# A change to a kernel

A Trainium2 kernel in raw Bass. Each change is traced through the code before it is run; then its result is given, and at the end why.

## The inputs

From the reference program:

~~~python
kernel_name = 'mk_conv_preact_d4_conv_nchw16_r2_c6fa05'
~~~

The reference program's inputs, by name, type and shape:

~~~text
x: float32 [8, 16, 112, 112]
L0_conv_w_qkv: float32 [48, 16]
L0_conv_w_proj: float32 [16, 16]
L0_conv_b_proj: float32 [16]
L0_conv_rel_pos_h: float32 [7, 1]
L0_conv_rel_pos_w: float32 [7, 1]
L1_conv_weight: float32 [16, 144]
L2_conv_W: float32 [4, 4, 48, 48, 3, 3]
L2_conv_b: float32 [4, 4, 48]
L3_conv_weight_int8: float32 [16, 16, 3, 3]
L3_conv_scale_weight: float32 [16]
L3_conv_bias: float32 [16]
~~~

## The kernel

This version passes the check below. Parts that the changes do not touch are left out, as marked.

~~~python
import numpy as np
import concourse.bass as bass
from concourse import mybir
from contextlib import ExitStack
FP32 = mybir.dt.float32
BF16 = mybir.dt.bfloat16
ALU = mybir.AluOpType
ACT = mybir.ActivationFunctionType
AX = mybir.AxisListType
B, CH, H, W = 8, 16, 112, 112
PW = 4
WPX = PW * PW
BLK = 7
BROWS = H // BLK
BP = BLK * CH
WROWS = BROWS // PW
CHUNK = PW * W
NWIN = W // PW
SUBS = 4
SW = NWIN // SUBS
G = H // 2
HG = G // 2
XP = W + 2
EPS = 1e-5
COLS, ROWS = 4, 4
PARTS = {"C": 4, "I": 4}
CONV_BANKS = 4
RIGHT, UP, DOWN = 0, 1, 2
def cell_outs(col, row):
    if col == COLS - 1:
        return [RIGHT] if row == ROWS - 1 else [DOWN]
    return {0: [RIGHT, DOWN], ROWS - 1: [RIGHT, UP]}.get(row, [RIGHT, UP, DOWN])
def cell_inputs(col, row):
    if col == 0:
        return [], [0]
    return [0, 1], ([2] if 0 < row < ROWS - 1 else [])
CELLS = [(c, r) for c in range(COLS) for r in range(ROWS)]
SLOTS = 4
def x_step(n_out):
    return {3: 2, 2: 2, 1: 4}[n_out]
def period(n_out):
    return {3: 4, 2: 2, 1: 4}[n_out]
def turns(n_out):
    return {3: 3, 2: 1, 1: 1}[n_out]
def strip_rows(n_out):
    return {3: 14, 2: 8, 1: 14}[n_out]
def slot_place(n_out, turn, slot):
    x, which = divmod(turn + slot, n_out)
    return turn + x, which
def passes(n_out, pair, single):
    xs = x_step(n_out)
    got = [("pair", x) for x in range(-1, xs + 1)] if pair else []
    return got + ([("single", x) for x in range(-1, xs + 1, 2)] if single else [])
def n_outs(n):
    return len(cell_outs(*CELLS[n])) if n >= 0 else 1
def w_width(n):
    return 32 * x_step(n_outs(n)) * n_outs(n)
def cell_passes(n):
    col, row = CELLS[n]
    return passes(len(cell_outs(col, row)), *cell_inputs(col, row))
W_SIZES = [len(cell_passes(n)) * w_width(n) for n in range(len(CELLS))]
W_FIRST = np.cumsum([0] + W_SIZES).tolist()
CONV1_PASSES = passes(1, [], [0])
def out_place(col, row, out):
    if out == RIGHT:
        return (row, 0)
    if out == UP:
        return (row - 1, 1)
    return (3, 1) if row == 2 and col > 0 else ("C", 0)
CONV1_CELL = 14
STRIPS = []
for _n, (_c, _r) in enumerate(CELLS):
    STRIPS += [(_n, g, q) for g in range(0, G, strip_rows(n_outs(_n))) for q in range(turns(n_outs(_n)))]
NS = len(STRIPS)
N1 = G // strip_rows(1)
LAST = len(CELLS) - 1
CELL_END = [1 + max(k for k, x in enumerate(STRIPS) if x[0] == n) for n in range(len(CELLS))]
CELL_START = [0] + CELL_END[:-1]
VEC_FIRST, VEC_LAST = 0, 3
VEC_START, VEC_END = CELL_START[VEC_FIRST], CELL_END[VEC_LAST]
NV = VEC_END - VEC_START
ADDED_BASE = 4
def bank_of(k):
    return (k - CELL_START[LAST] if k >= CELL_START[LAST] else k) % CONV_BANKS
def bank_before(k):
    earlier = [j for j in range(k) if bank_of(j) == bank_of(k)]
    return earlier[-1] if earlier else None
def strip_time():
    t, out = 0, []
    for s, g, q in STRIPS:
        if (s, g, q) == (CONV1_CELL, 0, 0):
            t += len(CONV1_PASSES) * G * W // 4
        out.append(t)
        t += len(cell_passes(s)) * strip_rows(n_outs(s)) * W // period(n_outs(s))
    return out, t
STRIP_T, IMAGE_T = strip_time()
NSUB = WROWS * SUBS
SUB0, SUB_DT = 0.185, 0.0315
def side_table(rows):
    rows = sorted(rows)
    table, k = [], 0
    for t in STRIP_T:
        upto = [r for r in rows if r[0] * IMAGE_T <= t]
        table.append(rows[k:len(upto)])
        k = len(upto)
    return table, rows[k:], rows
def _at(k):
    return STRIP_T[k] / IMAGE_T
def _sub_t(j):
    return SUB0 + SUB_DT * j
PE_SIDE, PE_REST, PE_ALL = side_table(
    [(_at(CELL_START[2] + 1), 0, "mean0", 0), (_at(CELL_START[2] + 3), 0, "var0", 0)]
    + [(_sub_t(SUBS * k) - 0.036, 1, "qkv", k) for k in range(WROWS)]
    + [(_sub_t(SUBS * k + SUBS - 1) + 0.068, 2, "proj", k) for k in range(WROWS)]
    + [(0.75, 3, "mean1", 0), (0.76, 3, "var1", 0)])
ACT_SIDE, ACT_REST, ACT_ALL = side_table(
    [(_sub_t(SUBS * k) - 0.058, 0, "norm", k) for k in range(WROWS)]
    + [(_sub_t(SUBS * k) - 0.028, 1, "qkv", k) for k in range(WROWS)]
    + [(_sub_t(j), 2, "exp", j) for j in range(NSUB)])
def conv_block(nc, x, wqkv, wproj, bproj, rel_bias, w1, wc, bc, w3, sw3, b3, g_blk, g_pair, g_own, out):
    ctx = ExitStack()
    with ctx:
        def sb(name, shape, dt=FP32):
            return ctx.enter_context(nc.sbuf_tensor(name, shape, dt))
        def sem(name):
            return ctx.enter_context(nc.semaphore(name))
        x1_dram = nc.dram_tensor("x1_scratch", [CH, H, W], FP32, kind="Internal").ap()
        x3_dram = nc.dram_tensor("x3_scratch", [B, 2 * CH, G * W], FP32, kind="Internal").ap()
        prm_dram = nc.dram_tensor("prm_scratch", [3, B * 2 * CH], FP32, kind="Internal").ap()
        P = [sb(f"pair{r}", [128, G, XP]) for r in range(ROWS)]
        C = sb("single", [128, G, XP])
        XR = sb("stream", [64, G, W])
        X2, X1 = XR[0:32], XR[32:64]
        w_conv = [sb(f"w_cells{k}", [128, max(W_SIZES)]) for k in range(2)]
        w_c1 = sb("w_conv1", [128, len(CONV1_PASSES) * 128])
        b_cell = sb("b_cells", [128, 3 * len(CELLS)])
        wq_sb = sb("w_qkv_sb", [BP, 3, BP])
        wp_sb = sb("w_proj_sb", [BP, BP])
        bp_sb = sb("b_proj_sb", [BP, 1])
        relb = sb("rel_bias_sb", [BP, WPX * WPX])
        gb = sb("g_blk_sb", [BP, BP])
# ... lines 142 to 145 left out
        X = sb("x_block", [BP, BROWS * W])
        QKV = sb("qkv", [BP, 2, 3, CHUNK])
        E = sb("scores", [BP, 2, SW, WPX * WPX])
        mx = sb("score_max", [BP, SW * WPX])
        den = sb("softmax_sum", [BP, SW * WPX])
        num = sb("weighted_sum", [BP, SW * WPX])
        att = sb("att", [BP, 2, CHUNK])
        st0 = sb("stats0", [BP, WROWS, 6])
        st2 = sb("stats2", [64, 4 * N1, 6])
        mv0 = sb("meanvar0", [BP, 2])
        mv1 = sb("meanvar1", [BP, 2])
        mv2 = sb("meanvar2", [64, 2])
        cur3 = sb("meanvar3", [32, 4])
        all3 = sb("meanvar3_all", [32, 4, B])
        nm0 = sb("norm0", [BP, 4])
        nm1 = sb("norm1", [64, 4])
        nm2 = sb("norm2", [64, 4])
        nm3 = sb("norm3", [32, 4, B])
        dev1 = sb("deviation1", [BP, 1])
        ext = sb("extremes", [32, 2, B])
        prmF = sb("prm_last", [128, 2, 2])
        scF = sb("scale_last", [128, 8])
        swF = sb("sw_last", [128, 2])
        conv_bank = [ctx.enter_context(nc.psum_tensor(f"conv_bank{k}", [128, 512], FP32))
                     for k in range(CONV_BANKS)]
        side_ps = ctx.enter_context(nc.psum_tensor("side_banks", [128, 3, 512], FP32))
        stat_ps = ctx.enter_context(nc.psum_tensor("stat_bank", [128, 512], FP32))
        relw = E[:, 0, 0, :]
        flat = [t[:].rearrange("p g x -> p (g x)") for t in (*P, C)]
        XF = [flat[t][:, 0:G * W] for t in range(2)]
        VF = flat[2]
        Q = [flat[3].bitcast(BF16)[:, t * G * XP:(t + 1) * G * XP].rearrange("p (g x) -> p g x", g=G)
             for t in range(2)]
        QH = [flat[4].bitcast(BF16)[:, t * G * XP:(t + 1) * G * XP].rearrange("p (g x) -> p g x", g=G)
              for t in range(2)]
        w3f = w_conv[0][:, 0:6 * 128]
        w3b = w_conv[1][:].bitcast(BF16)[:, 0:6 * 128]
        amaxF = w_conv[1][:, 6 * 128:6 * 128 + B * 32]
        consts_in = sem("consts_in")
        zeroed = sem("zeroed")
        half_set = sem("half_set")
        relb_ready = sem("relb_ready")
        x_in = sem("x_in")
        x1_stored = sem("x1_stored")
        x1_in = sem("x1_in")
# ... lines 191 to 201 left out
        sp_held = sem("sp_held")
        norm_sems = [{n: sem(f"{n}{k}") for n in ("meanvar_ready", "mean_done", "spread_ready",
                                                  "var_done", "base_ready", "rstd_done", "norm_ready")}
                     for k in range(4)]
        xn_ready = sem("xn_ready")
        qkv_done = sem("qkv_done")
        qkv_ready = sem("qkv_ready")
        scores_ready = sem("scores_ready")
        exp_done = sem("exp_done")
        att_ready = sem("att_ready")
        proj_done = sem("proj_done")
        x1_ready = sem("x1_ready")
# ... lines 214 to 251 left out
        def part_rows(key, h):
            size = G // len(halo[key])
            return h * size, (h + 1) * size
        def halo_dmas(key, h):
            at_edge = h in (0, len(halo[key]) - 1)
            return {"C": 5, "I": 5 + 2 * at_edge, 0: 2 + at_edge}.get(key[0], 2)
        def halo_value(i, key, batch, h):
            return (i * n_batches[key] + (batch + 1)) * halo_dmas(key, h) * 16
        def tensor_of(key):
            return {"C": C, "I": P[0]}.get(key[0]) or P[key[0]]
        def wait_relu(eng, i, k):
            eng.wait_ge(relu_done, i * NS + k + 1)
            if VEC_START <= k < VEC_END:
                if eng is nc.sync:
                    eng.sem_inc(sp_held, 1)
                eng.wait_ge(vec_relu_done, i * NV + k - VEC_START + 1)
        def wait_strip(eng, i, k):
            n, g, turn = STRIPS[k]
            eng.wait_ge(conv_done, i * NS + k - turn + turns(n_outs(n)))
            for key, batch in reads[n] if n < LAST and turn == 0 else []:
                if tensor_of(key) in [tensor_of(filled[n, o][0]) for o in cell_outs(*CELLS[n])]:
                    for h in range(1, len(halo[key])):
                        if g <= part_rows(key, h)[0] - 1 < g + strip_rows(n_outs(n)):
                            eng.wait_ge(halo[key][h], halo_value(i, key, batch, h))
        def slot_operands(k, slot):
            n, g, turn = STRIPS[k]
            outs, ng = cell_outs(*CELLS[n]), strip_rows(n_outs(n))
            x, which = slot_place(len(outs), turn, slot)
            at = slice(32 * slot, 32 * slot + 32)
            src = conv_bank[bank_of(k)][at, 0:ng * W // period(len(outs))].rearrange("p (g j) -> p g j", g=ng)
            if n == LAST:
                dst = src
            else:
                key = filled[n, outs[which]][0]
                dst = pixels(tensor_of(key), 32 * key[1], 32 * key[1] + 32, g, n, x)
            b = 3 * n + outs[which]
            return dst, src, b_cell[at, b:b + 1]
        def pixels(T, lo, hi, g, s, x):
            step = period(n_outs(s))
            return T[lo:hi, g:g + strip_rows(n_outs(s)), 1 + x:1 + x + W - step + 1:step]
        block = ctx.enter_context(nc.Block())
        @block.sync
        def _(sp):
            def load_x(i):
                for k in range(BLK):
                    sp.dma_start(X[k * CH:(k + 1) * CH, :].rearrange("c (r w) -> c r w", w=W),
                                 x[i, :, k * BROWS:(k + 1) * BROWS, :]).then_inc(x_in, 16)
            def store_x1(i):
                sp.wait_ge(x1_ready, (i + 1) * WROWS)
                if not (isinstance(i, int) and i == 0):
                    sp.wait_ge(x1_in, i * 2 * 16)
                for k in range(BLK):
                    sp.dma_start(x1_dram[:, k * BROWS:(k + 1) * BROWS, :],
                                 X[k * CH:(k + 1) * CH, :].rearrange("c (r w) -> c r w", w=W)
                                 ).then_inc(x1_stored, 16)
            def fetch_x1(i):
                if not (isinstance(i, int) and i == 0):
                    sp.wait_ge(moved, i)
                sp.wait_ge(x1_stored, (i + 1) * BLK * 16)
                for r in range(2):
                    sp.dma_start(X1[r * CH:(r + 1) * CH],
                                 x1_dram.rearrange("c (g r) w -> c g r w", r=2)[:, :, r, :]
                                 ).then_inc(x1_in, 16)
            def send_halos(key, h):
                T = tensor_of(key)
# ... lines 317 to 321 left out
                if key[0] not in ("C", "I"):
                    at = 64 + own
                    sp.dma_start(T[at:at + 16, top:hi, :], T[own + 16:own + 32, top - 1:hi - 1, :]).then_inc(s, 16)
                    sp.dma_start(T[at + 16:at + 32, lo:bot, :], T[own:own + 16, lo + 1:bot + 1, :]).then_inc(s, 16)
                    if key[0] == 0:
                        at += edge_p
                        sp.dma_start(T[at:at + 16, edge_g, :], zero_row[:]).then_inc(s, 16)
                    return
                sp.dma_start(T[32:48, top:hi, :], T[16:32, top - 1:hi - 1, :]).then_inc(s, 16)
                sp.dma_start(T[48:64, lo:bot, :], T[0:16, lo + 1:bot + 1, :]).then_inc(s, 16)
                sp.dma_start(T[64:96, lo:hi, 0:XP - 1], T[0:32, lo:hi, 1:XP]).then_inc(s, 16)
                sp.dma_start(T[96:112, top:hi, 0:XP - 1], T[16:32, top - 1:hi - 1, 1:XP]).then_inc(s, 16)
                sp.dma_start(T[112:128, lo:bot, 0:XP - 1], T[0:16, lo + 1:bot + 1, 1:XP]).then_inc(s, 16)
                if key[0] == "I" and edge_g is not None:
                    for at in (32 + edge_p, 96 + edge_p):
                        sp.dma_start(T[at:at + 16, edge_g, :], zero_row[:]).then_inc(s, 16)
            def load_w(n):
                sp.dma_start(w_conv[n % 2][:, 0:W_SIZES[n]], wc[:, W_FIRST[n]:W_FIRST[n + 1]]).then_inc(w_in[n % 2], 16)
            def input_halos(i, s):
                for h in range(4):
                    sp.wait_ge(c_ready, i * 8 + 4 * (s + 1) + h + 1)
                    send_halos(("I", 0), h)
            def main(i, side):
                if side is not None:
                    load_x(side)
                for n, (col, row) in enumerate(CELLS):
                    for quarter in range(4 if n < LAST else 0):
                        keys = [filled[n, o][0] for o in reversed(cell_outs(col, row))]
                        keys = [k for k in keys if len(halo[k]) == 4 or quarter % 2]
                        if keys:
                            rows = min((quarter + 1) * G // 4 + 1, G)
                            strips = -(-rows // strip_rows(n_outs(n))) * turns(n_outs(n))
                            wait_relu(sp, i, CELL_START[n] + strips - 1)
                        for key in keys:
                            send_halos(key, quarter * len(halo[key]) // 4)
# ... lines 357 to 362 left out
                    if n + 2 < len(CELLS) or side is not None:
                        sp.wait_ge(conv_done, i * NS + CELL_END[n])
                        load_w((n + 2) % len(CELLS))
                    if n == CONV1_CELL and side is not None:
# ... lines 367 to 400 left out
            for t in range(2):
                for h in range(2):
                    sp.wait_ge(q_ready, t * N1 + (HG // 14 + 1 if h == 0 else N1))
                    lo, hi = h * HG, (h + 1) * HG
                    top, bot = max(lo, 1), min(hi, G - 1)
# ... lines 406 to 422 left out
        def _(pool):
            pool.memset(minus_half[:], -0.5).then_inc(half_set, 1)
            pool.wait_ge(half_set, 1)
            def clear(ap, counted, n):
                if n:
                    pool.wait_ge(counted, n)
                pool.memset(ap, 0.0).then_inc(counted, 1)
                return n + 1
# ... lines 431 to 437 left out
            pool.wait_ge(zeroed, n)
            def rstd(i, k, nm, n):
                p = nm.shape[0]
                s = norm_sems[k]
                pool.wait_ge(s["base_ready"], i + 1)
                nc.gpsimd.tensor_tensor(nm[:, 2], nm[:, 1], minus_half[0:p, 0:n],
                                        ALU.pow).then_inc(s["rstd_done"], 1)
# ... lines 445 to 461 left out
        def _(act):
            def side_step(i, kind, k):
                if kind == "norm":
                    act.wait_ge(norm_sems[0]["norm_ready"], i + 1)
                    act.wait_ge(qkv_done, i * WROWS + k)
                    act.wait_ge(proj_done, i * WROWS + max(k - 1, 0))
                    nc.scalar.activation(att[:, k % 2], X[:, k * CHUNK:(k + 1) * CHUNK], ACT.Identity,
                                         bias=nm0[:, 3:4], scale=nm0[:, 2:3]).then_inc(xn_ready, 1)
                elif kind == "qkv":
                    act.wait_ge(qkv_done, i * WROWS + k + 1)
                    act.wait_ge(att_ready, i * NSUB + SUBS * max(k - 1, 0))
                    nc.scalar.activation(QKV[:, k % 2], side_ps[0:BP, :, 0:CHUNK], ACT.Copy
                                         ).then_inc(qkv_ready, 1)
                else:
                    act.wait_ge(scores_ready, i * NSUB + k + 1)
                    nc.scalar.activation(E[:, k % 2], E[:, k % 2], ACT.Exp).then_inc(exp_done, 1)
            def conv_input(i, s, parts=(0, 1, 2, 3)):
                k, nm = (1, nm1) if s < 0 else (2, nm2)
                if 0 in parts:
                    act.wait_ge(norm_sems[k]["norm_ready"], i + 1)
                    if s < 0:
                        act.wait_ge(x1_in, (i + 1) * 32)
                edges = [0, *(q * G // 4 + 1 for q in (1, 2, 3)), G]
                for lo, hi in [(edges[q], edges[q + 1]) for q in parts]:
                    nc.scalar.activation(P[0][0:32, lo:hi, 1:W + 1], X1[:, lo:hi, :], ACT.Identity,
                                         bias=nm[32:64, 3:4], scale=nm[32:64, 2:3]).then_inc(c_ready, 1)
            def main(i, side):
                for k, (n, g, turn) in enumerate(STRIPS):
# ... lines 490 to 496 left out
                    wait_strip(act, i, k)
                    for slot in range(SLOTS // 2 if VEC_START <= k < VEC_END else SLOTS):
                        dst, src, bias = slot_operands(k, slot)
                        done = nc.scalar.activation(dst, src, ACT.Relu, bias=bias)
# ... lines 501 to 507 left out
            with act.Fori(0, B - 1) as b:
                main(b, b + 1)
            main(B - 1, None)
            act.wait_ge(scales_ready, 1)
            for t in range(2):
                act.wait_ge(xf_in[t], 16)
                for c in range(N1):
                    if t:
                        act.wait_ge(q_ready, c + 1)
                    nc.scalar.activation(VF[:, c * 14 * W:(c + 1) * 14 * W], XF[t][:, c * 14 * W:(c + 1) * 14 * W],
                                         ACT.Identity, bias=scF[:, 4 + t:5 + t], scale=scF[:, 2 + t:3 + t]
                                         ).then_inc(v_ready, 1)
            for s in range(28):
                act.wait_ge(conv3_done, s + 1)
                ps = conv_bank[s % CONV_BANKS][:, 0:4 * W]
                nc.scalar.activation(ps, ps, ACT.Identity, bias=swF[:, 1:2], scale=scF[:, 6:7]).then_inc(scaled, 1)
        @block.tensor
        def _(pe):
            def mean_step(i, k, mv, gmat, p, n=1):
                s = norm_sems[k]
                pe.wait_ge(s["meanvar_ready"], i + 1)
                nc.tensor.matmul(stat_ps[0:p, 0:n], gmat, mv[:, 0:n], start=True, stop=True).then_inc(s["mean_done"], 1)
            def var_step(i, k, mv, gmat, p, n=1):
                s = norm_sems[k]
                pe.wait_ge(s["spread_ready"], i + 1)
                nc.tensor.matmul(stat_ps[0:p, 0:2 * n], gmat, mv[:, 0:2 * n], start=True, stop=True
                                 ).then_inc(s["var_done"], 1)
            def side_step(i, kind, k):
                if kind == "mean0":
                    mean_step(i, 0, mv0, gb[:], BP)
                elif kind == "var0":
                    var_step(i, 0, mv0, gb[:], BP)
                elif kind == "mean1":
                    mean_step(i, 1, mv1, gb[:], BP)
                elif kind == "var1":
                    var_step(i, 1, mv1, gp[:], 64)
                elif kind == "qkv":
                    pe.wait_ge(xn_ready, i * WROWS + k + 1)
                    pe.wait_ge(qkv_ready, i * WROWS + k)
                    pe.wait_ge(x1_ready, i * WROWS + max(k - 1, 0))
                    rhs = att[:, k % 2, :].rearrange("p (i w j) -> p w i j", i=PW, j=PW)
                    for o in range(3):
                        done = nc.tensor.matmul(side_ps[0:BP, o, 0:CHUNK], wq_sb[:, o, :], rhs, start=True, stop=True)
                    done.then_inc(qkv_done, 1)
                else:
                    pe.wait_ge(att_ready, i * NSUB + SUBS * (k + 1))
                    pe.wait_ge(qkv_ready, i * WROWS + min(k + 2, WROWS))
                    rhs = att[:, k % 2, :].rearrange("p (w i j) -> p i w j", i=PW, j=PW)
                    nc.tensor.matmul(side_ps[0:BP, 0, 0:CHUNK], wp_sb[:], rhs, start=True, stop=True
                                     ).then_inc(proj_done, 1)
            def conv_strip(s, g, turn, ps, T_of, w):
                todo = CONV1_PASSES if s < 0 else cell_passes(s)
                for q, (kind, x) in enumerate(todo):
                    m = q * w_width(s) + 32 * turn
                    rhs = pixels(T_of(kind), 0, 128, g, s, turn + x)
                    done = nc.tensor.matmul(ps[:, 0:strip_rows(n_outs(s)) * W // period(n_outs(s))],
                                            w[:, m:m + 32 * SLOTS], rhs, start=q == 0, stop=q == len(todo) - 1)
                return done
            def wait_rows(i, s, g):
                ng = strip_rows(n_outs(s))
                for key, batch in reads[s]:
                    for h in range(len(halo[key])):
                        if g <= part_rows(key, h)[0] < g + ng:
                            pe.wait_ge(halo[key][h], halo_value(i, key, batch, h))
            def conv1(i):
                pe.wait_ge(x1_ready, (i + 1) * WROWS)
                for n in range(N1):
                    wait_rows(i, -1, 14 * n)
                    if n >= 3:
                        pe.wait_ge(added1, i * N1 + n - 2)
                    conv_strip(-1, 14 * n, 0, side_ps[:, n % 3, :], lambda kind: P[0], w_c1).then_inc(conv1_done, 1)
            def norm2(i):
                mean_step(i, 2, mv2[32:64], go[32:64, :], 64)
                var_step(i, 2, mv2[32:64], go[32:64, :], 64)
            def main(i, side):
                for k, (s, g, turn) in enumerate(STRIPS):
                    if side is not None:
                        for _, _, kind, j in PE_SIDE[k]:
                            side_step(side, kind, j)
                        if k == CELL_START[CONV1_CELL]:
                            conv1(side)
                        if k == CELL_END[CONV1_CELL] - 1:
                            norm2(side)
                    if turn == 0:
                        wait_rows(i, s, g)
                    if k == CELL_START[s]:
                        pe.wait_ge(w_in[s % 2], (i * 8 + s // 2 + 1) * 16)
                    if k >= CONV_BANKS:
                        wait_relu(pe, i, bank_before(k))
                    else:
                        pe.wait_ge(added, ADDED_BASE + i * N1 - N1 + k + 1)
                    conv_strip(s, g, turn, conv_bank[bank_of(k)],
                               lambda kind: P[0] if s == 0 else C if kind == "single" else P[CELLS[s][1]],
                               w_conv[s % 2]).then_inc(conv_done, 1)
            pe.wait_ge(consts_in, N_CONST * 16)
            for _, _, kind, j in PE_ALL:
                side_step(0, kind, j)
            pe.wait_ge(zeroed, N_ZERO)
            conv1(0)
            norm2(0)
# ... lines 608 to 612 left out
            var_step(0, 3, flat3, go[0:32, :], 64, B)
            pe.wait_ge(w3_ready, 1)
            pe.wait_ge(q_zeroed, N_QZERO)
            pe.wait_ge(added, ADDED_BASE + B * N1)
            for s in range(28):
                t, g = s // 14, 4 * (s % 14)
                if g % HG == 0:
                    pe.wait_ge(q_halo[t][g // HG], 8 * 16)
                if s >= CONV_BANKS:
                    pe.wait_ge(summed, s - CONV_BANKS + 1)
                for q in range(6):
                    T, dx = (Q, QH)[q // 3][t], q % 3
                    done = nc.tensor.matmul(conv_bank[s % CONV_BANKS][:, 0:4 * W], w3b[:, q * 128:(q + 1) * 128],
                                            T[:, g:g + 4, dx:dx + W], start=q == 0, stop=q == 5)
                done.then_inc(conv3_done, 1)
        @block.vector
        def _(dve):
            class Chain:
                def __init__(self, s, per_image):
                    self.s, self.per, self.n, self.i = s, per_image, 0, 0
                def start(self, i):
                    self.i, self.n = i, 0
                def inc(self, ins):
                    self.n += 1
                    return ins.then_inc(self.s, 1)
                def wait(self):
                    dve.wait_ge(self.s, self.i * self.per + self.n)
                def hold(self):
                    self.wait()
                    dve.sem_inc(held, 1)
                def end(self):
                    assert self.n == self.per, self.n
            side = Chain(side_chain, SIDE_CHAIN)
            main_ = Chain(main_chain, MAIN_CHAIN)
            last = Chain(last_chain, 0)
            def norm(i, k, ch, mv, dev, nm, n=1, base=0):
                s = norm_sems[k]
                p, po = mv.shape[0], nm.shape[0]
                dve.wait_ge(s["mean_done"], i + 1)
                ch.inc(nc.vector.tensor_tensor(dev, mv[:, 0:n], stat_ps[base:base + p, 0:n], ALU.subtract))
                ch.wait()
                ch.inc(nc.vector.tensor_tensor(dev, dev, dev, ALU.mult))
                ch.wait()
                nc.vector.tensor_tensor(mv[:, n:2 * n], mv[:, n:2 * n], dev, ALU.add).then_inc(s["spread_ready"], 1)
                dve.wait_ge(s["var_done"], i + 1)
                ch.inc(nc.vector.tensor_copy(nm[:, 0:n], stat_ps[0:po, 0:n]))
                nc.vector.tensor_scalar(nm[:, n:2 * n], stat_ps[0:po, n:2 * n], EPS, None, ALU.add
                                        ).then_inc(s["base_ready"], 1)
                dve.wait_ge(s["rstd_done"], i + 1)
                ch.wait()
                nc.vector.scalar_tensor_tensor(nm[:, 3 * n:4 * n], nm[:, 0:n], -1.0, nm[:, 2 * n:3 * n],
                                               ALU.mult, ALU.mult).then_inc(s["norm_ready"], 1)
            def block_stats(i, k, mv, ch):
                for c in range(WROWS):
                    ch.inc(nc.vector.bn_stats(st0[:, c, :], X[:, c * CHUNK:(c + 1) * CHUNK]))
                ch.hold()
                nc.vector.bn_aggr(mv[:], st0[:].rearrange("p c k -> p (c k)")).then_inc(norm_sems[k]["meanvar_ready"], 1)
            def scores(i, j):
                k, s = divmod(j, SUBS)
                if s == 0:
                    dve.wait_ge(qkv_ready, i * WROWS + k + 1)
                lo, hi = s * SW * WPX, (s + 1) * SW * WPX
                shape = [BP, SW, WPX, WPX]
                q = QKV[:, k % 2, 0, lo:hi].rearrange("p (w a) -> p w a", a=WPX).unsqueeze(3).to_broadcast(shape)
                key = QKV[:, k % 2, 1, lo:hi].rearrange("p (w a) -> p w a", a=WPX).unsqueeze(2).to_broadcast(shape)
                e = E[:, j % 2]
                e4 = e.rearrange("p w (a b) -> p w a b", a=WPX)
                side.inc(nc.vector.tensor_tensor(e4, q, key, ALU.mult))
                side.wait()
                side.inc(nc.vector.tensor_tensor(e, e, relb[:].unsqueeze(1).to_broadcast([BP, SW, WPX * WPX]), ALU.add))
                side.wait()
                ea = e.rearrange("p w (a b) -> p (w a) b", a=WPX)
                dve.wait_ge(scores_ready, i * NSUB + j)
                side.inc(nc.vector.tensor_reduce(mx[:], ea, AX.X, ALU.max))
                side.wait()
                nc.vector.tensor_tensor(ea, ea, mx[:].unsqueeze(2).to_broadcast([BP, SW * WPX, WPX]), ALU.subtract
                                        ).then_inc(scores_ready, 1)
            def weigh(i, j):
                k, s = divmod(j, SUBS)
                lo, hi = s * SW * WPX, (s + 1) * SW * WPX
                e = E[:, j % 2]
                ea = e.rearrange("p w (a b) -> p (w a) b", a=WPX)
                e4 = e.rearrange("p w (a b) -> p w a b", a=WPX)
                v = QKV[:, k % 2, 2, lo:hi].rearrange("p (w a) -> p w a", a=WPX).unsqueeze(2).to_broadcast([BP, SW, WPX, WPX])
                dve.wait_ge(att_ready, i * NSUB + j)
                dve.wait_ge(exp_done, i * NSUB + j + 1)
                side.inc(nc.vector.tensor_reduce(den[:], ea, AX.X, ALU.add))
                side.wait()
                side.inc(nc.vector.tensor_tensor(e4, e4, v, ALU.mult))
                side.inc(nc.vector.reciprocal(den[:], den[:]))
                side.wait()
                side.inc(nc.vector.tensor_reduce(num[:], ea, AX.X, ALU.add))
                if s == 0:
                    dve.wait_ge(proj_done, i * WROWS + max(k - 1, 0))
                side.wait()
                nc.vector.tensor_tensor(att[:, k % 2, lo:hi], num[:], den[:], ALU.mult).then_inc(att_ready, 1)
            def residual(i, k):
                dve.wait_ge(proj_done, i * WROWS + k + 1)
                xc = X[:, k * CHUNK:(k + 1) * CHUNK]
                nc.vector.scalar_tensor_tensor(xc, side_ps[0:BP, 0, 0:CHUNK], bp_sb[:, 0:1], xc, ALU.add, ALU.add
                                               ).then_inc(x1_ready, 1)
            def add_strip(ps, xv, g, done_sem):
                for xo in range(4):
                    src = ps[32 * xo:32 * xo + 32, 0:14 * W // 4].rearrange("p (g j) -> p g j", g=14)
                    done = nc.vector.tensor_tensor(xv[:, g:g + 14, xo:W:4], src, xv[:, g:g + 14, xo:W:4], ALU.add)
                done.then_inc(done_sem, 1)
            def stream_stats(ch, xv, st, n):
                rows = xv.rearrange("p g w -> p (g w)")
                size = 14 * W // 4
                for c in range(4):
                    lo = (4 * n + c) * size
                    ch.inc(nc.vector.bn_stats(st[:, 4 * n + c, :], rows[:, lo:lo + size]))
            def empty_banks(i, first, last):
                for k in range(CELL_START[first], CELL_END[last]):
                    wait_strip(dve, i, k)
                    for slot in range(SLOTS // 2, SLOTS):
                        dst, src, bias = slot_operands(k, slot)
                        done = nc.vector.tensor_scalar(dst, src, bias, 0.0, ALU.add, ALU.max)
                    done.then_inc(vec_relu_done, 1)
            def attention(i, main_image=None, finished=None):
                side.start(i)
                dve.wait_ge(x_in, (i + 1) * BLK * 16)
                block_stats(i, 0, mv0, side)
                if main_image is not None:
                    empty_banks(main_image, VEC_FIRST, 1)
                norm(i, 0, side, mv0, nm0[:, 3:4], nm0)
                if main_image is not None:
                    empty_banks(main_image, 2, VEC_LAST)
                if finished is not None:
                    finish(finished)
                    move_stream(finished)
                scores(i, 0)
                for j in range(NSUB):
                    if j + 1 < NSUB:
                        scores(i, j + 1)
                    weigh(i, j)
                    if j >= SUBS and j % SUBS == 1:
                        residual(i, j // SUBS - 1)
                residual(i, WROWS - 1)
                dve.wait_ge(x1_ready, (i + 1) * WROWS)
                block_stats(i, 1, mv1, side)
                norm(i, 1, side, mv1, dev1[:], nm1)
                dve.wait_ge(x1_in, (i + 1) * 32)
                for n in range(N1):
                    dve.wait_ge(conv1_done, i * N1 + n + 1)
                    add_strip(side_ps[:, n % 3, :], X1, 14 * n, added1)
                    dve.wait_ge(added1, i * N1 + n + 1)
                    stream_stats(side, X1, st2[32:64], n)
                side.hold()
                nc.vector.bn_aggr(mv2[32:64], st2[32:64].rearrange("p c k -> p (c k)")
                                  ).then_inc(norm_sems[2]["meanvar_ready"], 1)
                norm(i, 2, side, mv2[32:64], nm2[32:64, 3:4], nm2[:], base=32)
                side.end()
            def finish(i):
                main_.start(i)
                for n in range(N1):
                    dve.wait_ge(added, ADDED_BASE + i * N1 + n + 1)
                    stream_stats(main_, X2, st2[0:32], n)
                main_.hold()
                main_.inc(nc.vector.bn_aggr(cur3[:, 0:2], st2[0:32].rearrange("p c k -> p (c k)")))
                rows = X2.rearrange("p g w -> p (g w)")
                main_.inc(nc.vector.tensor_reduce(cur3[:, 2:3], rows, AX.X, ALU.max))
                main_.inc(nc.vector.tensor_reduce(cur3[:, 3:4], rows, AX.X, ALU.min))
                main_.wait()
                main_.inc(nc.vector.tensor_copy(all3[:, :, bass.ds(i, 1)], cur3[:].unsqueeze(2)))
                main_.end()
            def move_stream(i):
                dve.wait_ge(x3_stored, (i + 1) * 16)
                nc.vector.tensor_copy(X2, X1).then_inc(moved, 1)
            def main(i, side_image, finished):
                if side_image is not None:
                    attention(side_image, i, finished)
                else:
                    empty_banks(i, VEC_FIRST, VEC_LAST)
                    finish(finished)
                    move_stream(finished)
                dve.wait_ge(moved, i + 1)
                for n in range(N1):
                    k = CELL_START[LAST] + n
                    dve.wait_ge(relu_done, i * NS + k + 1)
                    add_strip(conv_bank[bank_of(k)], X2, 14 * n, added)
            dve.sem_inc(added, ADDED_BASE)
            dve.wait_ge(consts_in, N_CONST * 16)
            nc.vector.tensor_tensor(relb[:], relb[:], relw, ALU.add).then_inc(relb_ready, 1)
            dve.wait_ge(relb_ready, 1)
            attention(0)
            nc.vector.tensor_copy(X2, X1).then_inc(moved, 1)
            main(0, 1, None)
            with dve.Fori(1, B - 1) as b:
                main(b, b + 1, b - 1)
            main(B - 1, None, B - 2)
            finish(B - 1)
            dve.wait_ge(main_chain, B * MAIN_CHAIN)
            last.start(0)
            f3 = all3[:].rearrange("p k b -> p (k b)")
            n3 = nm3[:].rearrange("p k b -> p (k b)")
            nc.vector.tensor_copy(nm3[:, 0, :], all3[:, 0, :]).then_inc(norm_sems[3]["meanvar_ready"], 1)
            norm(0, 3, last, f3[:, 0:2 * B], ext[:, 1, :], n3, B)
            dve.wait_ge(norm_sems[3]["norm_ready"], 1)
            rstd3, shift3 = nm3[:, 2, :], nm3[:, 3, :]
            for k in range(2):
                last.inc(nc.vector.tensor_tensor(ext[:, k, :], all3[:, 2 + k, :], rstd3, ALU.mult))
            last.wait()
            for k in range(2):
                last.inc(nc.vector.tensor_tensor(ext[:, k, :], ext[:, k, :], shift3, ALU.add))
            last.wait()
            nc.vector.scalar_tensor_tensor(ext[:, 0, :], ext[:, 1, :], -1.0, ext[:, 0, :], ALU.mult, ALU.max
                                           ).then_inc(amax_ready, 1)
            dve.wait_ge(w3_in, 16)
# ... lines 822 to 824 left out
            last.inc(nc.vector.tensor_reduce(scF[:, 0:1], amaxF, AX.X, ALU.max))
            last.wait()
            last.inc(nc.vector.tensor_scalar(scF[:, 0:1], scF[:, 0:1], 2.0 ** -7, None, ALU.mult))
            last.wait()
            last.inc(nc.vector.reciprocal(scF[:, 1:2], scF[:, 0:1]))
            last.inc(nc.vector.tensor_tensor(scF[:, 6:7], scF[:, 0:1], swF[:, 0:1], ALU.mult))
            last.wait()
            last.inc(nc.vector.tensor_scalar(scF[:, 2:4], prmF[:, 0, :], scF[:, 1:2], None, ALU.mult))
            last.inc(nc.vector.tensor_scalar(scF[:, 4:6], prmF[:, 1, :], scF[:, 1:2], None, ALU.mult))
            last.wait()
            nc.vector.tensor_copy(scF[:, 7:8], scF[:, 6:7]).then_inc(scales_ready, 1)
            dve.wait_ge(q_zeroed, N_QZERO)
            for t in range(2):
                for c in range(N1):
                    v = VF[:, c * 14 * W:(c + 1) * 14 * W]
                    dve.wait_ge(v_ready, t * N1 + c + 1)
                    last.inc(nc.vector.tensor_scalar(v, v, 127.0, -127.0, ALU.min, ALU.max))
                    last.wait()
                    nc.vector.tensor_scalar(Q[t][:, 14 * c:14 * (c + 1), 1:W + 1], v.rearrange("p (g w) -> p g w", w=W),
                                            ROUND, ROUND, ALU.add, ALU.subtract).then_inc(q_ready, 1)
            for s in range(28):
                t, g = s // 14, 4 * (s % 14)
                xc = XF[t][:, g * W:(g + 4) * W]
                dve.wait_ge(scaled, s + 1)
                nc.vector.tensor_tensor(xc, conv_bank[s % CONV_BANKS][:, 0:4 * W], xc, ALU.add).then_inc(summed, 1)
N_CONST = 12
N_ZERO = 5 * 5 + 1
N_QZERO = 8
ROUND = 1.5 * 2.0 ** 23
SIDE_CHAIN = 2 * (WROWS + 3) + NSUB * 7 + 4 * N1 + 3
MAIN_CHAIN = 4 * N1 + 4
# ... lines 856 to 865 left out
        ch = 16 * chans[grp]
# ... lines 867 to 877 left out
def _arrays(a):
# ... lines 879 to 900 left out
    bc = np.tile(a["L2_conv_b"].reshape(len(CELLS) * 3, CH).T, (2 * SLOTS, 1))
# ... lines 902 to 914 left out
    g_blk = np.tile(same, (BLK, BLK)) / (2 * BLK)
    g_pair = np.tile(same, (BLK, 4)) / (2 * BLK)
    g_own = np.kron(np.ones((2, 1)), np.tile(same, (2, 4))) / 4
    return {
        "x": x, "wqkv": wqkv, "wproj": wproj, "bproj": np.tile(a["L0_conv_b_proj"], BLK)[:, None],
        "rel_bias": rel, "w1": w1s, "wc": np.concatenate(wc, 1), "bc": bc, "w3": w3.reshape(128, -1),
        "sw3": np.tile(a["L3_conv_scale_weight"], 8)[:, None], "b3": np.tile(a["L3_conv_bias"], 8)[:, None],
        "g_blk": g_blk.astype(f), "g_pair": g_pair.astype(f), "g_own": g_own.astype(f),
    }
def kernel(**inputs):
    import concourse.bacc as _bacc
    from concourse.bass_utils import run_bass_kernel_spmd as _run
    nc = _bacc.Bacc("TRN2", target_bir_lowering=False, num_devices=1)
    arrays = {f"in_{n}": np.ascontiguousarray(v) for n, v in
              _arrays({n: np.asarray(v) for n, v in inputs.items()}).items()}
    args = [nc.dram_tensor(n, v.shape, mybir.dt.from_np(v.dtype), kind="ExternalInput").ap()
            for n, v in arrays.items()]
    args.append(nc.dram_tensor("out_dram", (B, CH, H, W), FP32, kind="ExternalOutput").ap())
    conv_block(nc, *args)
    r = _run(nc, [arrays], core_ids=[0])
    return r.results[0]["out_dram"]
~~~

## The check

Each version is built for the chip and then run in the instruction-level simulator with its race detector on. The run must end, and the outputs must be finite and agree with the reference within bounds. A version can fail by a data race, a semaphore race, a deadlock, NaN or inf, wrong values, a read of memory that it has not written, or a refusal by the build. The simulator fills memory that was never written with NaN and refuses most reads of bytes that still belong to an earlier tile.

## Change 1, to the kernel above

~~~diff
--- before.py
+++ after.py
@@ -110,12 +110,12 @@
     return SUB0 + SUB_DT * j
 PE_SIDE, PE_REST, PE_ALL = side_table(
     [(_at(CELL_START[2] + 1), 0, "mean0", 0), (_at(CELL_START[2] + 3), 0, "var0", 0)]
-    + [(_sub_t(SUBS * k) - 0.036, 1, "qkv", k) for k in range(WROWS)]
+    + [(_sub_t(SUBS * k) - 0.040, 1, "qkv", k) for k in range(WROWS)]
     + [(_sub_t(SUBS * k + SUBS - 1) + 0.068, 2, "proj", k) for k in range(WROWS)]
     + [(0.75, 3, "mean1", 0), (0.76, 3, "var1", 0)])
 ACT_SIDE, ACT_REST, ACT_ALL = side_table(
     [(_sub_t(SUBS * k) - 0.058, 0, "norm", k) for k in range(WROWS)]
-    + [(_sub_t(SUBS * k) - 0.028, 1, "qkv", k) for k in range(WROWS)]
+    + [(_sub_t(SUBS * k) - 0.032, 1, "qkv", k) for k in range(WROWS)]
     + [(_sub_t(j), 2, "exp", j) for j in range(NSUB)])
 def conv_block(nc, x, wqkv, wproj, bproj, rel_bias, w1, wc, bc, w3, sw3, b3, g_blk, g_pair, g_own, out):
     ctx = ExitStack()
@@ -171,6 +171,7 @@
         side_ps = ctx.enter_context(nc.psum_tensor("side_banks", [128, 3, 512], FP32))
         stat_ps = ctx.enter_context(nc.psum_tensor("stat_bank", [128, 512], FP32))
         relw = E[:, 0, 0, :]
+        STAT = stat_ps[:, CHUNK:512]
         flat = [t[:].rearrange("p g x -> p (g x)") for t in (*P, C)]
         XF = [flat[t][:, 0:G * W] for t in range(2)]
         VF = flat[2]
@@ -526,11 +527,11 @@
             def mean_step(i, k, mv, gmat, p, n=1):
                 s = norm_sems[k]
                 pe.wait_ge(s["meanvar_ready"], i + 1)
-                nc.tensor.matmul(stat_ps[0:p, 0:n], gmat, mv[:, 0:n], start=True, stop=True).then_inc(s["mean_done"], 1)
+                nc.tensor.matmul(STAT[0:p, 0:n], gmat, mv[:, 0:n], start=True, stop=True).then_inc(s["mean_done"], 1)
             def var_step(i, k, mv, gmat, p, n=1):
                 s = norm_sems[k]
                 pe.wait_ge(s["spread_ready"], i + 1)
-                nc.tensor.matmul(stat_ps[0:p, 0:2 * n], gmat, mv[:, 0:2 * n], start=True, stop=True
+                nc.tensor.matmul(STAT[0:p, 0:2 * n], gmat, mv[:, 0:2 * n], start=True, stop=True
                                  ).then_inc(s["var_done"], 1)
             def side_step(i, kind, k):
                 if kind == "mean0":
@@ -544,16 +545,15 @@
                 elif kind == "qkv":
                     pe.wait_ge(xn_ready, i * WROWS + k + 1)
                     pe.wait_ge(qkv_ready, i * WROWS + k)
-                    pe.wait_ge(x1_ready, i * WROWS + max(k - 1, 0))
                     rhs = att[:, k % 2, :].rearrange("p (i w j) -> p w i j", i=PW, j=PW)
                     for o in range(3):
                         done = nc.tensor.matmul(side_ps[0:BP, o, 0:CHUNK], wq_sb[:, o, :], rhs, start=True, stop=True)
                     done.then_inc(qkv_done, 1)
                 else:
                     pe.wait_ge(att_ready, i * NSUB + SUBS * (k + 1))
-                    pe.wait_ge(qkv_ready, i * WROWS + min(k + 2, WROWS))
+                    pe.wait_ge(x1_ready, i * WROWS + k)
                     rhs = att[:, k % 2, :].rearrange("p (w i j) -> p i w j", i=PW, j=PW)
-                    nc.tensor.matmul(side_ps[0:BP, 0, 0:CHUNK], wp_sb[:], rhs, start=True, stop=True
+                    nc.tensor.matmul(stat_ps[0:BP, 0:CHUNK], wp_sb[:], rhs, start=True, stop=True
                                      ).then_inc(proj_done, 1)
             def conv_strip(s, g, turn, ps, T_of, w):
                 todo = CONV1_PASSES if s < 0 else cell_passes(s)
@@ -570,7 +570,7 @@
                         if g <= part_rows(key, h)[0] < g + ng:
                             pe.wait_ge(halo[key][h], halo_value(i, key, batch, h))
             def conv1(i):
-                pe.wait_ge(x1_ready, (i + 1) * WROWS)
+                pe.wait_ge(qkv_ready, (i + 1) * WROWS)
                 for n in range(N1):
                     wait_rows(i, -1, 14 * n)
                     if n >= 3:
@@ -649,22 +649,26 @@
                 s = norm_sems[k]
                 p, po = mv.shape[0], nm.shape[0]
                 dve.wait_ge(s["mean_done"], i + 1)
-                ch.inc(nc.vector.tensor_tensor(dev, mv[:, 0:n], stat_ps[base:base + p, 0:n], ALU.subtract))
+                ch.inc(nc.vector.tensor_tensor(dev, mv[:, 0:n], STAT[base:base + p, 0:n], ALU.subtract))
                 ch.wait()
                 ch.inc(nc.vector.tensor_tensor(dev, dev, dev, ALU.mult))
                 ch.wait()
                 nc.vector.tensor_tensor(mv[:, n:2 * n], mv[:, n:2 * n], dev, ALU.add).then_inc(s["spread_ready"], 1)
                 dve.wait_ge(s["var_done"], i + 1)
-                ch.inc(nc.vector.tensor_copy(nm[:, 0:n], stat_ps[0:po, 0:n]))
-                nc.vector.tensor_scalar(nm[:, n:2 * n], stat_ps[0:po, n:2 * n], EPS, None, ALU.add
+                ch.inc(nc.vector.tensor_copy(nm[:, 0:n], STAT[0:po, 0:n]))
+                nc.vector.tensor_scalar(nm[:, n:2 * n], STAT[0:po, n:2 * n], EPS, None, ALU.add
                                         ).then_inc(s["base_ready"], 1)
                 dve.wait_ge(s["rstd_done"], i + 1)
                 ch.wait()
                 nc.vector.scalar_tensor_tensor(nm[:, 3 * n:4 * n], nm[:, 0:n], -1.0, nm[:, 2 * n:3 * n],
                                                ALU.mult, ALU.mult).then_inc(s["norm_ready"], 1)
-            def block_stats(i, k, mv, ch):
+            def block_stats(k, mv, ch):
                 for c in range(WROWS):
-                    ch.inc(nc.vector.bn_stats(st0[:, c, :], X[:, c * CHUNK:(c + 1) * CHUNK]))
+                    chunk_stats(ch, c)
+                aggregate(k, mv, ch)
+            def chunk_stats(ch, c):
+                ch.inc(nc.vector.bn_stats(st0[:, c, :], X[:, c * CHUNK:(c + 1) * CHUNK]))
+            def aggregate(k, mv, ch):
                 ch.hold()
                 nc.vector.bn_aggr(mv[:], st0[:].rearrange("p c k -> p (c k)")).then_inc(norm_sems[k]["meanvar_ready"], 1)
             def scores(i, j):
@@ -709,7 +713,7 @@
             def residual(i, k):
                 dve.wait_ge(proj_done, i * WROWS + k + 1)
                 xc = X[:, k * CHUNK:(k + 1) * CHUNK]
-                nc.vector.scalar_tensor_tensor(xc, side_ps[0:BP, 0, 0:CHUNK], bp_sb[:, 0:1], xc, ALU.add, ALU.add
+                nc.vector.scalar_tensor_tensor(xc, stat_ps[0:BP, 0:CHUNK], bp_sb[:, 0:1], xc, ALU.add, ALU.add
                                                ).then_inc(x1_ready, 1)
             def add_strip(ps, xv, g, done_sem):
                 for xo in range(4):
@@ -722,8 +726,8 @@
                 for c in range(4):
                     lo = (4 * n + c) * size
                     ch.inc(nc.vector.bn_stats(st[:, 4 * n + c, :], rows[:, lo:lo + size]))
-            def empty_banks(i, first, last):
-                for k in range(CELL_START[first], CELL_END[last]):
+            def empty_banks(i, first, end):
+                for k in range(first, end):
                     wait_strip(dve, i, k)
                     for slot in range(SLOTS // 2, SLOTS):
                         dst, src, bias = slot_operands(k, slot)
@@ -731,13 +735,20 @@
                     done.then_inc(vec_relu_done, 1)
             def attention(i, main_image=None, finished=None):
                 side.start(i)
-                dve.wait_ge(x_in, (i + 1) * BLK * 16)
-                block_stats(i, 0, mv0, side)
-                if main_image is not None:
-                    empty_banks(main_image, VEC_FIRST, 1)
+                if main_image is None:
+                    dve.wait_ge(x_in, (i + 1) * BLK * 16)
+                    block_stats(0, mv0, side)
+                else:
+                    empty_banks(main_image, 0, CELL_END[0])
+                    dve.wait_ge(x_in, (i + 1) * BLK * 16)
+                    for c in range(WROWS):
+                        lo = CELL_START[1] + c * turns(3)
+                        empty_banks(main_image, lo, lo + turns(3))
+                        chunk_stats(side, c)
+                    aggregate(0, mv0, side)
                 norm(i, 0, side, mv0, nm0[:, 3:4], nm0)
                 if main_image is not None:
-                    empty_banks(main_image, 2, VEC_LAST)
+                    empty_banks(main_image, CELL_START[2], VEC_END)
                 if finished is not None:
                     finish(finished)
                     move_stream(finished)
@@ -750,7 +761,7 @@
                         residual(i, j // SUBS - 1)
                 residual(i, WROWS - 1)
                 dve.wait_ge(x1_ready, (i + 1) * WROWS)
-                block_stats(i, 1, mv1, side)
+                block_stats(1, mv1, side)
                 norm(i, 1, side, mv1, dev1[:], nm1)
                 dve.wait_ge(x1_in, (i + 1) * 32)
                 for n in range(N1):
@@ -783,7 +794,7 @@
                 if side_image is not None:
                     attention(side_image, i, finished)
                 else:
-                    empty_banks(i, VEC_FIRST, VEC_LAST)
+                    empty_banks(i, VEC_START, VEC_END)
                     finish(finished)
                     move_stream(finished)
                 dve.wait_ge(moved, i + 1)
~~~

### Trace

1. The diff, in order.
- Side tables: PE "qkv" offset -0.036 becomes -0.040; ACT "qkv" offset -0.028 becomes -0.032.
- `STAT = stat_ps[:, CHUNK:512]`: columns 448..511 of the stat bank. Mean and var matmuls and the `norm` reads move there.
- PE "qkv" loses its `x1_ready` wait. "proj" swaps its `qkv_ready` wait for `x1_ready >= i*WROWS + k` and writes `stat_ps[0:BP, 0:CHUNK]` instead of `side_ps` bank 0.
- `conv1` waits `qkv_ready` instead of `x1_ready`.
- `block_stats` is split into `chunk_stats` and `aggregate`; `residual` reads `stat_ps`.
- `empty_banks` takes strip numbers; `attention` interleaves chunk statistics with cell 1's strips.

2. Sizes. WROWS = 16/4 = 4, NSUB = 16, CHUNK = 448. STAT has 64 columns; the widest use is 2*B = 16. The proj output is 448 fp32, so both fit one 2 KiB bank. Every matmul there is a single start/stop, so clearing the written bits of the bank destroys no open accumulation. Vector instructions that read STAT take one PSUM input. Legal.

3. Can PE write the stat bank while vector reads it? proj k waits `x1_ready` for residual k-1, which is the earlier reader. For proj 0, `att_ready` comes from vector work after `norm(i, 0, ...)`, whose STAT reads are covered by `base_ready`, `rstd_done` and `ch.wait()`. mean1 waits `meanvar_ready`, which follows `dve.wait_ge(x1_ready, (i + 1) * WROWS)`. This matters because the Trainium skill's PSUM page makes collisions a matter of bank and quadrant, not columns. Closed.

4. Does the new proj wait make a cycle? residual 0 is issued at j = 5, residual 1 at j = 9, residual 2 at j = 13. proj 1 needs `att_ready` 8, from j = 7, after residual 0. proj 3 needs j = 15, after residual 2. No cycle there.

5. side_ps. qkv k waits `qkv_ready` k, so ACT has copied the previous banks out. proj no longer uses bank 0, so its removed waits protected nothing else there. conv1 waits for all four copies. The next image's qkv 0 follows the conv1 adds through norm0 and `xn_ready`. att slots keep `proj_done` in "norm" and `weigh`. Closed.

6. Vector interleaving. Cell 0 has 7 strips, cell 1 has 12, cell 2 starts at 19, VEC_END is 38. Trips c = 0..3 take strips 7..9, 10..12, 13..15, 16..18; then 19..37 follow. All strips are emptied once, in order. The chain count is still four bn_stats per call. mean0 sits at strip 20, while PE reaching it needs vector strip 16 only; vector then runs strips 17 and 18 and aggregates, for which conv is already done. No cycle.

7. The side tables need real strip numbers. Column 0: 2 passes per strip; cells take 7*896 = 6272, 12*784 = 9408, 9408, 6272, total 31360. Columns 1 and 2: 7*1792 = 12544, 12*2352 = 28224, 28224, 12544, total 81536 each. Column 3: 9408 + 14112 + 14112 + 9408 = 47040. conv1: 3*56*112/4 = 4704. IMAGE_T = 31360 + 163072 + 47040 + 4704 = 246176. Strip starts: cell 4 at k = 38, cell 5 at k = 45 (t = 43904), cell 6 at k = 57 (t = 72128), cell 7 at k = 69 (t = 100352).

8. The wait to test against is in `wait_strip`: `eng.wait_ge(conv_done, i * NS + k - turn + turns(n_outs(n)))`. In a three-output cell, ACT cannot finish even turn 0 until PE has issued and completed all three turns. So an ACT step placed at turn 1 or 2 needs PE beyond the whole group. Question: does a PE step that waits on such an ACT step sit inside the same group?

9. k = 0. ACT norm 0: 0.127*246176 = 31264, strip 38. PE qkv 0: 0.145 gives 35696, strip 41 (36736). Cell 4 has one turn. ACT qkv 0: 37665, strip 42; PE reaches 41 after relu 37. Fine.

10. k = 1. ACT norm 1: 0.253 gives 62283, offset 7.81 in cell 5, strip 53, turn 2 of group 51..53. PE qkv 1: 0.271 gives 66714, offset 9.70, strip 55, past that group. ACT qkv 1: 68683, strip 56. Fine.

11. k = 2. ACT norm 2: 0.379*246176 = 93300.7. Strip 66 starts at 72128 + 9*2352 = 93296, which is smaller, so the row goes to strip 67, turn 1 of group 66..68. PE qkv 2: 0.397*246176 = 97731.9. Strip 67 starts at 95648, strip 68 at 98000, so the row goes to strip 68, turn 2 of the same group. With the old 0.401 it was 98716.6, which lands on strip 69, outside the group.

12. Following it. Before strip 68, PE runs `side_step` "qkv" with k = 2 and stops at `pe.wait_ge(xn_ready, i * WROWS + k + 1)`, third norm of that image. That increment comes from ACT norm 2 in the row for strip 67. ACT must first finish iteration 66, whose `wait_strip` needs conv_done i*130 + 66 - 0 + 3 = 69 strips, strip 68 included. PE issues strip 68 only after the qkv step. The two engines wait on each other.

13. Can something else release it? `xn_ready` is incremented only by "norm" in the printed code, and `conv_done` by PE's conv strip. Vector's `empty_banks` takes only strips below 38. The head of ACT's strip loop is partly left out, but running the row for strip 67 at any point of its iteration still follows iteration 66. The preamble handles image 0 through PE_ALL, so it is met in the first main pass with side = 1.

14. k = 3. ACT norm 3: 124319, strip 83. PE qkv 3: 128750, strip 85, turn 2 of group 83..85. ACT needs only strip 82 before strip 83's side row, so this one is free when the side row precedes `wait_strip`, as the unchanged strip 85 placement also required. ACT qkv 1..3 now sorts just ahead of exp 3, 7, 11 (0.279 against 0.2795); it needs only qkv_done and older `att_ready`, so no cycle.

15. The bank moves and waits hold. The shifted PE table row does not: it puts qkv 2 before strip 68 while its producer sits behind ACT's wait for strip 68. This holds on every schedule, so the forecast is a stall of PE and ACT in the first main image.

Verdict before the run: it deadlocks (chance of passing: 4 in 100).

### Result

The version deadlocked.

~~~text
DeadlockException: Deadlock detected!
simulate(): machine quiescent with 13 timeline(s) still parked — deadlock:
  Core 0: ACT waits for PE, PE waits for ACT.
  The program has branches, so an instruction said to be still to come may never run.
  Core 0: ACT is stuck at I-1913 (Activation, kernel.py:501): conv_done (Sem109) is 68 and must be >= 69. PE I-3201 (Matmult, kernel.py:563) adds 1 on each pass of its loop, and PE is stuck in that loop at I-3896; 259 more instructions would add to it.
  Core 0: PE is stuck at I-3896 (EventSemaphore, just before kernel.py:550): xn_ready (Sem148) is 6 and must be >= 7. ACT I-1670 (Activation, kernel.py:
~~~

## Trying a fix

Steps 11 and 12 found this. ACT's conv_done 68 against 69 is strip 66's group wait, and PE's xn_ready 6 against 7 is qkv 2 of side image 1. The message is cut in PE's entry. PE qkv 2 must fall after strip 68; -0.038 supplies that, still earlier than -0.036.

~~~diff
--- before.py
+++ after.py
@@ -111,5 +111,5 @@
 PE_SIDE, PE_REST, PE_ALL = side_table(
     [(_at(CELL_START[2] + 1), 0, "mean0", 0), (_at(CELL_START[2] + 3), 0, "var0", 0)]
-    + [(_sub_t(SUBS * k) - 0.040, 1, "qkv", k) for k in range(WROWS)]
+    + [(_sub_t(SUBS * k) - 0.038, 1, "qkv", k) for k in range(WROWS)]
     + [(_sub_t(SUBS * k + SUBS - 1) + 0.068, 2, "proj", k) for k in range(WROWS)]
     + [(0.75, 3, "mean1", 0), (0.76, 3, "var1", 0)])
~~~

PE qkv 2 moves to 0.399 * 246176 = 98224, past strip 68 at 98000, so to strip 69. Then conv_done can reach 69 first. The other PE qkv rows stay at strips 41, 55 and 85, and ACT qkv rows at 42, 56, 69 and 86 follow their producers. The remaining risk is a race in the new bank sharing or in left-out lines, which the deadlock could have hidden; the traced waits make it small. Chance of passing: 88 in 100.

The patched version passed the check.

The run confirms that PE's qkv 2 row was the fault and that the rest of change 1 passes with it; no hunk was tested alone, and the patched version was not run on a chip. The patch cures the cycle. It gives up half of PE's 0.004 shift; qkv 2 returns to strip 69, qkv 1 stays at 55. "must fall after strip 68" is too strong: ACT's norm could move earlier instead.

## Why change 1 failed

The rule comes from the code: `side_table` puts a step before the first strip whose time reaches it, while `wait_strip` makes ACT wait for the whole group of turns, `k - turn + turns(n_outs(n))`. So a PE step placed before the last turn of a three-turn group must not wait for an ACT step that comes after ACT has emptied a strip of that group.

In the first kernel the offset 0.036 protected these lines: it kept PE's qkv 2 outside the group of strips 66 to 68.

A chip would hang too: both waits are unsatisfiable in program order, a cause the Trainium skill's hang page lists (not run).

The trace in hindsight. Steps 11 and 12 decided it. Two harmless counts are false. Step 6, "needs vector strip 16 only": before strip 20 PE last waited on `bank_before(19)`, strip 15. Step 9, "PE reaches 41 after relu 37": the side step precedes that wait, so PE has by then waited for relu 36. Steps 13 and 14 touch the left-out head of ACT's loop; the result settles that norm 2 does not run before strip 66 is emptied. The patched version leaves the bank moves and waits of steps 2 to 6 unchanged, and it passed.

To carry over. When a time offset that schedules one engine's side steps among strips is shifted, recompute the strip each step lands on, and check that no consumer waits ahead of a strip whose completion its producer's engine must see first; a wait for a whole group of turns reaches to the group's last strip.
